# A change to a kernel

A Trainium2 kernel in raw Bass. Each change is traced through the code before it is run; then its result is given, and at the end why.

## The inputs

From the reference program:

~~~python
kernel_name = 'mk_adaln_d1_jaxref_r4_69b49a'
~~~

The reference program's inputs, by name, type and shape:

~~~text
L0_attn_out: float32 [4, 2048, 256]
L0_attn_Ww: float32 [256, 256]
L0_attn_Wr: float32 [256, 256]
L0_attn_decay: float32 [4]
L0_attn_log_alpha: float32 [4]
L0_ffn_w1_w: float32 [1024, 256]
L0_ffn_w1_s: float32 [1024]
L0_ffn_w2_w: float32 [1024, 256]
L0_ffn_w2_s: float32 [1024]
L0_ffn_h1_w: float32 [1024, 1024]
L0_ffn_h1_s: float32 [1024]
L0_ffn_h2_w: float32 [1024, 1024]
L0_ffn_h2_s: float32 [1024]
L0_ffn_w3_w: float32 [256, 1024]
L0_ffn_w3_s: float32 [256]
L0_c: float32 [4, 256]
L0_wmod: float32 [256, 1536]
~~~

## The kernel

This version passes the check below. Parts that the changes do not touch are left out, as marked.

~~~python
from contextlib import ExitStack
import numpy as np
import concourse.bass as bass
from concourse import mybir
F32 = mybir.dt.float32
F32R = mybir.dt.float32r
I32 = mybir.dt.int32
U16 = mybir.dt.uint16
ACT = mybir.ActivationFunctionType
ALU = mybir.AluOpType
AX = mybir.AxisListType
P = 128
B, T, D = 4, 2048, 256
H, DH, C = 4, 64, 64
# ... lines 15 to 18 left out
NP = NB * (H // 2)
STEPS = T // C
TOK = NB * P
# ... lines 22 to 34 left out
UNIT_SLOTS = 2
CO_E, CO_DIST, CO_ID = 0, 1, 2
# ... lines 37 to 40 left out
CO_BLK = CO_MASK + MASKS * C
CO_UP = CO_BLK + 2
CO_TURN = CO_UP + C
# ... lines 44 to 51 stand in the diff
    c = np.zeros((P, CO_N), np.float32)
    p = np.arange(P)[:, None]
    j, i = p % C, np.arange(C)[None, :]
# ... lines 55 to 68 left out
def half(k):
    return slice(C * k, C * k + C)
def adaln_block(nc, x, wts, wv, wr, wmod, cT, scales, s3, decay, const, out):
    with ExitStack() as ctx:
        def sb(name, shape, dt=F32, c=ctx):
            return c.enter_context(nc.sbuf_tensor(name, [P] + list(shape), dt))
        def sem(name):
            return ctx.enter_context(nc.semaphore(name))
        def sems(name, n):
# ... lines 78 to 84 stand in the diff
    with ExitStack() as before:
        w_raw = sb("w_raw", [BLOCKS, P], F32, before)
    w_hi = sb("w_hi", [BLOCKS, P], F32R)
# ... lines 88 to 103 left out
    rT = [sb(f"rT{i}", [NP, 2, C + 1]) for i in range(2)]
    xin = sb("xin", [NB, D])
    last = sb("last", [NB, D])
    slot_low = sb("slot_low", [SLOTS // UNIT_SLOTS])
    any_low = sb("any_low", [1])
    row_low = sb("row_low", [1])
    NPAIR = H // 2
    DEC_PAIR, DEC_ALL, DEC_ALPHA = slice(0, NPAIR), slice(NPAIR, NPAIR + H), slice(NPAIR + H, NPAIR + H + NPAIR)
    with ExitStack() as early:
        wmod_sb = sb("wmod_sb", [KT, 6 * D], F32, early)
        cT_sb = sb("cT_sb", [KT, B], F32, early)
        scT = sb("scT", [KT, B], F32, early)
        scB = sb("scB", [KT, B, C], F32, early)
        s3_sb = sb("s3_sb", [KT], F32, early)
        gate_col = sb("gate_col", [2, KT, B], F32, early)
        sgn = sb("sgn", [2, KT, B], F32, early)
        mag = sb("mag", [2, KT, B], F32, early)
        gate_cols = sb("gate_cols", [2, KT, B, C], F32, early)
        dec = sb("dec", [NPAIR + H + NPAIR], F32, early)
# ... lines 123 to 130 stand in the diff
    x_in, x_next = sem("x_in"), sem("x_next")
# ... lines 132 to 138 stand in the diff
        "spread_done", "mod_full", "gates_spread", "col_full"))
    shift_ready, gates_ready, cols_ready, near_tables, tables_ready, heads_ready, wr_ready = (sem(k) for k in (
        "shift_ready", "gates_ready", "cols_ready", "near_tables", "tables_ready", "heads_ready", "wr_ready"))
    pool_done, cleared, warm_set = sem("pool_done"), sem("cleared"), sem("warm_set")
    ident = con[:, CO_ID:CO_ID + P]
# ... lines 144 to 156 left out
    gram = sb("gram", [2, NP, C])
    intra = [sb(f"intra{i}", [2, NP, C]) for i in range(2)]
    rg = sb("rg", [NP, 2, C])
    near, cross, far = (sb(k, [2, NP, C]) for k in ("near", "cross", "far"))
# ... lines 161 to 188 left out
    ln1_stats, ln1_mv, ln1_ve, ln1_rstd = sem("ln1_stats"), sem("ln1_mv"), sem("ln1_ve"), sem("ln1_rstd")
    h_mid, h_ready, sq_ready, ss_ready = sem("h_mid"), sem("h_ready"), sem("sq_ready"), sem("ss_ready")
    ss_floor, rinv_ready, r_ready, gah_ready, base_ready = (sem(k) for k in (
        "ss_floor", "rinv_ready", "r_ready", "gah_ready", "base_ready"))
    hT_full, hT_ready, rT_full, rT_ready = (sem(k) for k in ("hT_full", "hT_ready", "rT_full", "rT_ready"))
    v_full, v_ready, kg_ready = sem("v_full"), sem("v_ready"), sem("kg_ready")
    keys_in, last_in = sem("keys_in"), sem("last_in")
    gram_full, intra_ready, rg_ready = sem("gram_full"), sem("intra_ready"), sem("rg_ready")
    gram_ready, silu_loaded = sems("gram_ready", 2), sem("silu_loaded")
    near_ready, cross_ready, far_ready = sem("near_ready"), sem("cross_ready"), sem("far_ready")
    low_ready, sub_ready, term_ready = sem("low_ready"), sems("sub_ready", FS), sems("term_ready", FS - 1)
    inv_ready, inv_t_ready, inv_moved, diag_ready = sem("inv_ready"), sem("inv_t_ready"), sem("inv_moved"), sem("diag_ready")
    step_full, step_ready, square_turned, square_ready = (sem(k) for k in (
        "step_full", "step_ready", "square_turned", "square_ready"))
    first_full, first_ready, rest_full = sem("first_full"), sem("first_ready"), sem("rest_full")
    mi_full, mi_ready, own_full, own_ready = sem("mi_full"), sem("mi_ready"), sem("own_full"), sem("own_ready")
    pred_full, inter_full, u_ready, vn_full, vn_ready, ds_full, state_ready = (sem(k) for k in (
        "pred_full", "inter_full", "u_ready", "vn_full", "vn_ready", "ds_full", "state_ready"))
    state_decayed = sem("state_decayed")
    o_state_ready, oT_ready, ao_full, ao_scaled, x1_ready = sem("o_state_ready"), sem("oT_ready"), sem("ao_full"), sem("ao_scaled"), sem("x1_ready")
    ln2_stats, ln2_mv, ln2_ve, ln2_rstd, xn2_ready = (sem(k) for k in (
        "ln2_stats", "ln2_mv", "ln2_ve", "ln2_rstd", "xn2_ready"))
    h2T_full, h2_ready, xh_ready, xl_ready = sem("h2T_full"), sem("h2_ready"), sem("xh_ready"), sem("xl_ready")
    l_full, l_act, l_ready = sems("l_full", 3), sems("l_act", 3), sems("l_ready", 3)
    prod_ready, l1_hi = sem("prod_ready"), sem("l1_hi")
    y_full, y_mid, y_ready = sems("y_full", NB), sems("y_mid", NB), sem("y_ready")
    y_out = sem("y_out")
    y_last = sems("y_last", NB)
    w_in = sem("w_in")
    y_half = sems("y_half", NB)
    layers = [(name, m, 0) for name in ("l1", "l2", "l3") for m in range(HK)]
    late = [("l3", m, 0) for m in range(HK)]
    def listed(first, columns, between):
        items = list(first)
# ... lines 223 to 225 left out
    mixed = listed([("rg", 0, 0), ("start", 0, 1)], late + layers[:2 * HK], {
        ("l3", 0): [("norm2", 0, 0)],
        ("l3", 1): [("values", 0, 1), ("pred", 0, 0), ("gram", 0, 1), ("turn", 0, 0), ("intra", 0, 1), ("u", 0, 0)],
        ("l3", 2): [("fs", 0, 1)],
        ("l3", 3): [("fs", 1, 1)],
        ("l3", 4): [("fs", 2, 1)],
        ("l3", 5): [("ln2", 0, 0), ("fs", 3, 1)],
        ("l3", 6): [("ln2", 1, 0), ("expand", 0, 1)],
        ("l3", 7): [("parts", 0, 0), ("silu", 0, 0), ("y", 0, 0), ("y", 1, 0)],
        ("l1", 7): [("lead", 0, 0), ("far", 0, 1), ("stats", 0, 2)],
# ... lines 236 to 238 left out
        ("l2", 3): [("length", 0, 2)],
        ("l2", 4): [("n", 3, 1), ("state", 0, 0)],
        ("l2", 5): [("unit", 0, 2)],
# ... lines 242 to 261 stand in the diff
        ("l2", 2): [("n", 3, 0), ("round", 5, 0), ("keys", 0, 0), ("square", 0, 1)],
        ("l2", 3): [("solve", 0, 0), ("round", 6, 0), ("length", 0, 1)],
        ("l2", 4): [("old", 0, 0), ("solve", 1, 0), ("round", 7, 0), ("unit", 0, 1)],
        ("l2", 5): [("state", 0, 0), ("round", 8, 0)],
        ("l2", 6): [("round", 9, 0), ("attn_out", 0, 0), ("start", 0, 1), ("rg", 0, 1)],
        ("l2", 7): [("round", 10, 0), ("values", 0, 1), ("norm2", 0, 1), ("gram", 0, 1), ("intra", 0, 1), ("residual", 0, 1)],
    })
    third = listed([], late + layers[:2 * HK], {
        ("l3", 0): [("round", 11, 0), ("fs", 0, 0)],
        ("l3", 1): [("round", 12, 0), ("pred", 0, 0), ("turn", 0, 0), ("u", 0, 0), ("fs", 1, 0)],
        ("l3", 2): [("round", 13, 0), ("fs", 2, 0)],
        ("l3", 3): [("fs", 3, 0)],
        ("l3", 4): [("ln2", 0, 0), ("expand", 0, 0), ("stats", 0, 1)],
        ("l3", 5): [("ln2", 1, 0)],
        ("l3", 6): [("n", 1, 0), ("far", 0, 0), ("norm", 0, 1), ("residual", 0, 1), ("square", 0, 1)],
        ("l3", 7): [("parts", 0, 0), ("silu", 0, 0), ("length", 0, 1), ("n", 2, 0), ("y", 0, 0), ("unit", 0, 1), ("y", 1, 0), ("n", 3, 0)],
        ("l1", 0): [("start", 0, 1)],
        ("l1", 2): [("gram", 0, 1), ("intra", 0, 1)],
        ("l1", 7): [("solve", 0, 0), ("fs", 0, 1), ("fs", 1, 1)],
        ("l2", 0): [("old", 0, 0), ("values", 0, 1), ("keys", 0, 0), ("fs", 2, 1)],
        ("l2", 1): [("solve", 1, 0), ("fs", 3, 1), ("expand", 0, 1), ("stats", 0, 2)],
        ("l2", 2): [("state", 0, 0), ("norm", 0, 2)],
        ("l2", 3): [("far", 0, 1), ("n", 1, 1), ("square", 0, 2)],
        ("l2", 4): [("length", 0, 2), ("attn_out", 0, 0), ("residual", 0, 2)],
# ... lines 286 to 327 left out
    def second_one(a):
        return isinstance(a, int) and a == 1
# ... lines 330 to 335 left out
    def turned_r(a):
        return mlp[1][:] if second_one(a) else duo[0][:, 1, :]
    def grams(a, e):
        bank = mlp[e] if second_one(a) else duo[1][:, e, :]
# ... lines 340 to 354 left out
    def store_last(eng, c):
        for b in range(NB):
            eng.wait_ge(y_last[b], 1)
            eng.dma_start(tokens(out, c, STEPS - 1)[:, b:b + 1, :], y[half(c), b:b + 1, :]).then_inc(y_out, 16)
    with nc.Block() as block:
        @block.sync
        def _(sp):
            def load(parts):
                for dst, blk, count in parts:
                    sp.dma_start(w_full[:, dst:dst + count, :],
                                 wts[blk // SLOT].rearrange("p (b n) -> p b n", n=P)[:, blk % SLOT:blk % SLOT + count, :]).then_inc(w_in, 32 // len(parts))
            def load_layers(m):
                for k in range(HK):
                    if k == 0:
                        after(sp, y_full[NB - 1], m - 1)
                    else:
                        sp.wait_ge(l_full[0], nth(m, k - 1))
                    load([(KT * i, w + KT * k, KT) for i, w in enumerate((BLK_W1, BLK_W2))])
                for k in range(HK):
                    if k == 0:
                        sp.wait_ge(l_full[0], nth(m, HK - 1))
                    else:
                        sp.wait_ge(l_full[1], nth(m, k - 1))
                    load([(0, BLK_H1 + HK * k, HK)])
            def load_late(m):
                for k in range(HK):
                    if k == 0:
                        sp.wait_ge(l_full[1], nth(m, HK - 1))
                    else:
                        sp.wait_ge(l_full[2], nth(m, k - 1))
                    load([(0, BLK_H2 + HK * k, HK)])
            def load_last(m):
                for k in range(NB):
                    if k == 0:
                        sp.wait_ge(l_full[2], nth(m, HK - 1))
                    else:
                        sp.wait_ge(y_full[k - 1], m)
                    load([(0, BLK_W3, SLOT)])
                    sp.wait_ge(y_half[k], m)
# ... lines 394 to 396 left out
            def keys(p):
                kg_rows = kg[p][:].rearrange("p (b q) e d -> p b (q e d)", b=NB)
                for c in range(2):
                    sp.dma_start(kg_rows[C * c + 1:C * c + C], r[C * c:C * c + C - 1]).then_inc(keys_in, 16)
                    sp.dma_start(kg_rows[C * c:C * c + 1], last[C * c:C * c + 1]).then_inc(keys_in, 16)
            def last_token(n):
                sp.wait_ge(keys_in, 64 * (n + 1))
                for c in range(2):
                    sp.dma_start(last[C * c:C * c + 1], r[C * c + C - 1:C * c + C]).then_inc(last_in, 16)
            def move_inverse(a):
                sp.wait_ge(inv_t_ready, a + 1)
                for c in range(2):
                    sp.dma_start(first_inv_t[half(1 - c)], square_t[half(c)]).then_inc(inv_moved, 16)
            def load_tokens(t):
                for c in range(2):
                    sp.dma_start(xin[half(c)], tokens(x, c, t)).then_inc(x_in, 16)
            def attention(a, p):
                sp.wait_ge(base_ready, a + 1)
                if not isinstance(a, int) or a + 1 < STEPS:
                    load_tokens(a + 1)
                sp.wait_ge(r_ready, a + 1)
                keys(p)
                last_token(a)
            def step(general, n, g, items):
                whole = not isinstance(n, int)
                if items is mixed and (whole or n + 1 < STEPS):
                    attention(n + 1, 1 - g)
                if whole or 2 <= n <= STEPS + 1:
# ... lines 425 to 427 left out
                    if items is third:
                        attention(n + 1, 1 - g)
                    if items is mixed and (whole or n + 1 < STEPS):
                        move_inverse(n + 1)
                    if not whole and n == STEPS + 1:
                        store_last(sp, 0)
                    else:
                        sp.wait_ge(y_ready, n - 1)
                        for c in range(2):
                            sp.dma_start(tokens(out, c, n - 2), y[half(c)]).then_inc(y_out, 16)
                if general and (whole or n <= STEPS):
                    load_layers(n)
                if items is second:
                    attention(n + 1, 1 - g)
            sp.dma_start(dec[:], decay).then_inc(decay_in, 16)
            sp.dma_start(con[:, 0:CO_FIRST], const[:, 0:CO_FIRST]).then_inc(first_in, 16)
            load_tokens(0)
# ... lines 445 to 462 stand in the diff
            sp.wait_ge(r_ready, 2)
            keys(1)
            last_token(1)
            sp.wait_ge(flag_set, 1)
            any_bits = sp.value_load(flag_i[0:1, 0:1], min_val=0, max_val=1)
            with sp.If(any_bits > 0):
                program(True)
            with sp.Else():
                program(False)
            sp.wait_ge(y_out, 32 * (STEPS + 1))
        @block.gpsimd
        def _(pool):
# ... lines 475 to 482 left out
            def masked(dst, mask, e):
                return pool.tensor_tensor(dst[:, e].rearrange("p (b q) n -> p b (q n)", b=NB),
                                          gram[:, e].rearrange("p (b q) n -> p b (q n)", b=NB),
                                          level_mask[:, mask, e].rearrange("p q n -> p (q n)").unsqueeze(1).to_broadcast([P, NB, P]), ALU.mult)
            def step(n, g, items):
                def part(name, k, a, p):
                    now = a + 1
                    if name == "round":
                        for u in ROUNDS_POOL.get(k, ()):
                            slot = slice(SLOT * u, SLOT * (u + 1))
                            pool.wait_ge(checked, u // UNIT_SLOTS + 1)
                            pool.tensor_copy(w_hi[:, slot, :], w_raw[:, slot, :]).then_inc(rounded[1], 1)
                    if name == "ready":
# ... lines 496 to 500 left out
                    if name == "residual":
                        if items is alone:
                            pool.wait_ge(gates_ready, NB)
                        if items is opening:
                            pool.wait_ge(xl_ready, n)
                        pool.wait_ge(h_ready, now)
                        after(pool, x1_ready, a - 1)
                        pool.tensor_tensor(base[p][:], h_of(a)[:], ga, ALU.mult).then_inc(gah_ready, 1)
                        pool.wait_ge(gah_ready, now)
                        pool.tensor_tensor(base[p][:], x_of(a)[:], base[p][:], ALU.add).then_inc(base_ready, 1)
                    if name == "rg":
                        if items is alone:
                            pool.wait_ge(heads_ready, 1)
                        pool.wait_ge(rT_ready, now)
                        pool.tensor_tensor(rg[:].rearrange("p (b q) c n -> p b (q c) n", b=NB),
                                           rT[p][:].rearrange("p (b q) c n -> p b (q c) n", b=NB)[:, :, :, 1:C + 1],
                                           head_decay[:].rearrange("p q c n -> p (q c) n").unsqueeze(1).to_broadcast([P, NB, H, C]),
                                           ALU.mult).then_inc(rg_ready, 1)
                    if name == "gram":
# ... lines 520 to 526 left out
                    if name == "l1":
                        pool.wait_ge(l1_hi, nth(n, k))
                        pool.tensor_tensor(act_lo[0][:, k, :], full[k % 3][:], act_hi[0][:, k, :].bitcast(F32), ALU.subtract).then_inc(l_ready[0], 1)
                    if name == "far":
                        if items is alone:
                            pool.wait_ge(inv_ready, now)
                        after(pool, mi_full, a)
                        for e in range(2):
                            ins = masked(far, 2, e)
                        ins.then_inc(far_ready, 1)
                    if (name == "lead" or name == "solve" and k == 0) and items is not alone:
# ... lines 538 to 551 left out
            pool.tensor_scalar(edec[:, 0:NPAIR + H], dec[:, 0:NPAIR + H], -1.0, None, ALU.mult).then_inc(pool_done, 1)
# ... lines 553 to 555 left out
            pool.tensor_tensor(gam[:], con[:, CO_E:CO_E + 1].to_broadcast([P, 2 * NPAIR + H]), edec[:], ALU.pow).then_inc(exp_ready, 1)
            pool.memset(minus_half[:], -0.5).then_inc(pool_done, 1)
            pool.wait_ge(gamma_ready, 2)
            pool.tensor_tensor(powers[:], gam[:, DEC_ALL], con[:, CO_DIST:CO_DIST + 1].to_broadcast([P, H]), ALU.pow).then_inc(pow_ready, 1)
# ... lines 560 to 567 left out
        def _(act):
# ... lines 569 to 575 left out
            def new_values(a):
                act.wait_ge(vn_full, a + 1)
                act.copy(vn[:].rearrange("p q e n -> p (q e n)"), solo[1][:]).then_inc(vn_ready, 1)
            def step(n, g, items):
                def part(name, k, a, p):
                    now = a + 1
                    if name == "check":
                        for i in CHECKS[k]:
                            act.wait_ge(hi_in[i], 16 * UNIT_SLOTS)
                            after(act, checked, i)
                            words = w_raw[:, UNIT_SLOTS * SLOT * i:UNIT_SLOTS * SLOT * (i + 1), :].rearrange("p b n -> p (b n)")
                            act.activation(low_bits[:], low_halves(words), ACT.Copy, accum_out=slot_low[:, i:i + 1]).then_inc(checked, 1)
                    if name == "round":
                        for u in ROUNDS_ACT.get(k, ()):
                            slot = slice(SLOT * u, SLOT * (u + 1))
                            act.wait_ge(checked, u // UNIT_SLOTS + 1)
                            act.copy(w_hi[:, slot, :], w_raw[:, slot, :]).then_inc(rounded[0], 1)
                    if name == "spread":
                        act.wait_ge(gate_done, 5)
                        act.copy(gate_cols[:].rearrange("p g k b n -> p (g k b) n"),
                                 gate_col[:].rearrange("p g k b -> p (g k b)").unsqueeze(2).to_broadcast([P, 2 * KT * B, C])).then_inc(gates_wide, 1)
                    if name == "gates":
                        for b in range(NB):
                            act.wait_ge(gates_spread, b + 1)
                            act.copy(mods[:, b, 2:4, :], mlp[b][:].rearrange("p (k d) -> p k d", k=2)).then_inc(gates_ready, 1)
                        act.wait_ge(cols_ready, 1)
                        act.wait_ge(small_in, 5 * 16)
# ... lines 603 to 608 stand in the diff
                    if name == "gram":
                        act.wait_ge(gram_full, now)
                        after(act, far_ready, a)
                        for e in range(2):
                            act.copy(gram[:, e], grams(a, e)[:, :, 0:C]).then_inc(gram_ready[e], 1)
                    if name == "n" and k == 3:
                        block_diagonal(a)
                    if name == "lead" or name == "solve" and k == 0:
                        act.wait_ge(own_full, now)
                        act.copy(vn[:].rearrange("p q e n -> p (q e n)"), solo[1][:]).then_inc(own_ready, 1)
                        act.wait_ge(mi_full, now)
                        act.activation(mi[:].rearrange("p k n -> p (k n)"), duo[0][:, 1, 2 * NP * HB:4 * NP * HB], ACT.Copy, scale=-1.0).then_inc(mi_ready, 1)
                    if name == "old":
                        act.wait_ge(inter_full, a)
                        act.copy(o_state[:].rearrange("p (b q) n -> p b (q n)", b=NB), duo[1][:, :, NP * DH:2 * NP * DH]).then_inc(o_state_ready, 1)
                    if name == "join" or name == "solve" and k == 1:
                        new_values(a)
                    if name == "ln2":
                        if k == 0:
                            act.wait_ge(h2T_full, n)
                        for b in range(B):
                            cols = slice(k * TOK + b * C, k * TOK + b * C + C)
                            ins = act.activation(h2[:].rearrange("p k b n -> p (k b n)")[:, cols], solo[1][:, cols], ACT.Identity,
# ... lines 632 to 636 left out
                    if name == "l1":
# ... lines 638 to 642 left out
                        for j in ([k - 1] if k > 0 else []) + ([k] if k == HK - 1 else []):
                            act.wait_ge(prod_ready, nth(n, j))
                            act.copy(act_hi[0][:, j, :], full[j % 3][:]).then_inc(l1_hi, 1)
# ... lines 646 to 658 left out
            act.wait_ge(c_in, 16)
            act.activation(scB[:].rearrange("p k b n -> p (k b) n"), cT_sb[:].rearrange("p k b -> p (k b)").unsqueeze(2).to_broadcast([P, KT * B, C]),
                           ACT.Silu).then_inc(spread_done, 1)
# ... lines 662 to 676 stand in the diff
            run(act, step)
            store_last(act, 1)
        @block.vector
        def _(dve):
# ... lines 681 to 691 left out
            def norm(name, nxt):
                a = nxt - 1
                if name == "stats":
                    if second_one(a):
# ... lines 696 to 723 left out
            def first_part(a):
                dve.wait_ge(first_full, a + 1)
                dve.transpose(square_t[:].rearrange("p k n -> p (k n)"), duo[1][:, 0, 0:2 * NP * HB]).then_inc(square_turned, 1)
                dve.tensor_tensor(first_two[:], first_inv_t, of_head(duo[1][:, 0, 2 * NP * HB:4 * NP * HB]), ALU.subtract).then_inc(first_ready, 1)
# ... lines 728 to 731 left out
            def step_part(a):
                dve.wait_ge(step_full, a + 1)
                dve.tensor_copy(step_nt[:].rearrange("p k n -> p (k n)"), duo[0][:, 0, 0:2 * NP * HB])
                dve.transpose(step_n.rearrange("p k n -> p (k n)"), duo[0][:, 0, 0:2 * NP * HB]).then_inc(step_ready, 1)
            def step(n, g, items):
# ... lines 737 to 739 left out
                def part(name, k, a, p):
# ... lines 741 to 743 left out
                    if name == "tables":
                        tables()
                    if name == "heads" and k == 1:
                        heads()
                    if name == "flag":
                        flag(k)
                    if name == "wr":
                        dve.wait_ge(small_in, 5 * 16)
                        for hp in range(NPAIR):
                            a = NPAIR + H + hp
                            ins = dve.tensor_scalar(wr_turned[:, hp, :], wr_turned[:, hp, :], gam[:, a:a + 1], None, ALU.mult)
                        ins.then_inc(wr_ready, 1)
                    if name == "masks":
                        masks()
# ... lines 758 to 764 stand in the diff
                        dve.tensor_copy(rT_cols[:, :, 1:C + 1], turned_r(a).rearrange("p (q n) -> p q n", n=C)).then_inc(rT_ready, 1)
                    if name == "keys":
                        dve.wait_ge(keys_in, 64 * now)
# ... lines 768 to 770 left out
                    if name == "intra":
                        if items is alone:
                            dve.wait_ge(tables_ready, 1)
                        dve.wait_ge(gram_ready[1], now)
                        for e in range(2):
                            ins = dve.tensor_tensor(intra[p][:, e], grams(a, e)[:, :, 1:C + 1], intra_mask[:, e].rearrange("p b q n -> p (b q) n"), ALU.mult)
                        ins.then_inc(intra_ready, 1)
                    if name == "u":
# ... lines 779 to 781 left out
                        dve.tensor_tensor(by_head, by_head, duo[0][:, :, 0:NP * DH].rearrange("p e (q d) -> p e q d", q=NP), ALU.subtract).then_inc(u_ready, 1)
                    if name == "fs" and k == 0:
# ... lines 784 to 845 left out
                    if name == "parts":
                        dve.wait_ge(h2_ready, KT * n)
                        flat = h2[:].rearrange("p k b n -> p k (b n)")
                        dve.tensor_copy(xh[:], flat).then_inc(xh_ready, 1)
                        dve.wait_ge(xh_ready, n)
                        dve.tensor_tensor(xl[:], flat, xh[:].bitcast(F32), ALU.subtract).then_inc(xl_ready, 1)
                    if name == "l1":
# ... lines 853 to 870 left out
                            ins.then_inc(y_last[k], 1)
                        elif k == NB - 1:
                            ins.then_inc(y_ready, 1)
# ... lines 874 to 886 stand in the diff
                        dve.tensor_tensor(intra_mask[:, e, b], near_pow[:, e * NPAIR:(e + 1) * NPAIR, :], up, ALU.mult)
                    ins = dve.tensor_copy(tail_decay[:].rearrange("p (q e) -> p e q", e=2)[:, e, :], near_pow[:, e * NPAIR:(e + 1) * NPAIR, C - 1])
                ins.then_inc(tables_ready, 1)
            def heads():
# ... lines 891 to 897 stand in the diff
                if k == 0:
                    dve.wait_ge(checked, SLOTS // UNIT_SLOTS)
                    dve.tensor_reduce(any_low[:], slot_low[:], AX.X, ALU.max).then_inc(flag_col, 1)
                if k == 1:
                    dve.wait_ge(flag_row, 1)
                    dve.tensor_reduce(row_low[0:1, :], duo[1][0:1, 1, 0:P], AX.X, ALU.max).then_inc(flag_col, 1)
# ... lines 904 to 925 left out
                dve.tensor_tensor(gate_col[:, 1], gate_col[:, 1], s3_sb[:].unsqueeze(2).to_broadcast([P, KT, B]), ALU.mult).then_inc(gate_done, 1)
            dve.wait_ge(exp_ready, 1)
            dve.tensor_scalar(gam[:, 0:NPAIR + H], gam[:, 0:NPAIR + H], 1.0, None, ALU.add).then_inc(gamma_ready, 1)
# ... lines 929 to 936 stand in the diff
            dve.wait_ge(shift_ready, 2)
            norm("norm", 1)
# ... lines 939 to 944 left out
        def _(pe):
            def program(general):
                run(pe, lambda *args: step(general, *args))
            def first_term(m, c, to):
                return pe.matmul(of_head(duo[0][half(to), 0, 0:2 * NP * HB])[:, m, :], cross[half(c), m // NP, m % NP, :], inv[half(c), m, :], start=True, stop=True)
            def square_and_term(m, rows):
                return pe.matmul(duo[1][rows, 0, :].rearrange("p (t k n) -> p t k n", t=2, n=HB)[:, :, m, :], step_nt[rows, m, :],
                                 step_and_inv[rows, :, m, :], start=True, stop=True)
            def inner(m, c):
                return pe.matmul(of_head(duo[0][half(c), 1, 2 * NP * HB:4 * NP * HB])[:, m, :], far[half(c), m // NP, m % NP, :],
                                 diag[half(c), m, HB:C], start=True, stop=True)
            def own(p, m, c):
                e, (b, hp) = m // NP, pair_of[m % NP]
                hd = 2 * hp + e
                return pe.matmul(solo[1][half(c), m % NP * P + DH * e:m % NP * P + DH * e + DH], diag[half(c), m, :],
                                 v[p][half(c), b, hd * DH:(hd + 1) * DH], start=m == 0, stop=m == 2 * NP - 1)
# ... lines 961 to 966 left out
            def warm(count, bank):
                for _ in range(count):
                    pe.matmul(bank, o_state[:, 0, :], o_state[:].rearrange("p q n -> p (q n)"), start=True, stop=True)
            def step(general, n, g, items):
# ... lines 971 to 1049 left out
                def part(name, k, a, p):
                    now = a + 1
                    if name in ("l1", "l2", "l3"):
# ... lines 1053 to 1061 left out
                    if name == "cols" and k == 0:
# ... lines 1063 to 1068 left out
                    if name == "gates":
                        pe.wait_ge(cols_ready, 1)
                        pe.wait_ge(gates_wide, 1)
                        for b in range(NB):
                            for i in range(2 * KT):
                                mm = pe.transpose(mlp[b][:, i * P:(i + 1) * P], gate_cols[:, i // KT, i % KT, 2 * b:2 * b + 2, :].rearrange("p b n -> p (b n)"), ident)
                            mm.then_inc(gates_spread, 1)
                    if name == "warm":
                        warm(k, duo[0][:, 1, :])
                    if name == "flag" and k == 0:
                        pe.wait_ge(flag_col, 1)
                        pe.transpose(duo[1][0:1, 1, 0:P], any_low[:], ident).then_inc(flag_row, 1)
# ... lines 1081 to 1090 stand in the diff
                        if second_one(a):
                            pe.wait_ge(gates_ready, NB)
                        else:
                            after(pe, state_ready, a if items is second else a - 1)
                        h_a, in_h = h_of(a), turned_h(a)
                        for kt in range(KT):
                            for b in range(NB):
                                mm = pe.transpose(in_h[:, (kt * NB + b) * P:(kt * NB + b + 1) * P], h_a[:, b, kt * P:(kt + 1) * P], ident)
                        mm.then_inc(hT_full, 1)
                    if name == ("start_r" if items is alone else "start"):
                        in_r = turned_r(a)
                        pe.wait_ge(r_ready, now)
                        for q, (b, hp) in enumerate(pair_of):
                            mm = pe.transpose(in_r[:, q * P:(q + 1) * P], r[:, b, hp * P:(hp + 1) * P], ident)
                        mm.then_inc(rT_full, 1)
                    if name == "values":
                        if items is alone:
# ... lines 1108 to 1112 left out
                        if items is mixed:
                            pe.wait_ge(rT_ready, n + 1)
# ... lines 1115 to 1119 left out
                    if name == "gram":
                        pe.wait_ge(const_in, 16)
                        pe.wait_ge(rT_ready, now)
# ... lines 1123 to 1129 left out
                    if name == "pred":
                        pe.wait_ge(const_in, 16)
                        pe.wait_ge(hT_ready, now if items is alone else begun(n, items))
                        pe.wait_ge(rT_ready, now if items is alone else begun(n, items))
# ... lines 1134 to 1234 left out
                    if name == "attn_out":
# ... lines 1236 to 1238 left out
                        for b in range(NB):
                            for hp in range(H // 2):
                                mm = pe.matmul(duo[1][:, 0, b * D:(b + 1) * D], o_state[:, b * (H // 2) + hp, :], wr_turned[:, hp, :],
                                               start=hp == 0, stop=hp == H // 2 - 1)
                        mm.then_inc(ao_full, 1)
                    if name == "turn":
                        if items is opening:
                            pe.wait_ge(vn_ready, n)
                        pe.wait_ge(xn2_ready, n)
                        for kt in range(KT):
                            for b in range(NB):
                                mm = pe.transpose(solo[1][:, (kt * NB + b) * P:(kt * NB + b + 1) * P], xn2[:, b, kt * P:(kt + 1) * P], ident)
                        mm.then_inc(h2T_full, 1)
                walk(part, n, g, items)
            def shift(b):
                for k in range(KT):
                    mm = pe.matmul(duo[1][:, b, :], scB[:, k, 2 * b:2 * b + 2, :].rearrange("p b n -> p (b n)"), wmod_sb[:, k, 0:2 * D],
                                   start=k == 0, stop=k == KT - 1)
                mm.then_inc(mod_full, 1)
            pe.wait_ge(warm_set, 1)
            warm(WARM_START, mlp[1][:])
# ... lines 1260 to 1271 stand in the diff
            with pe.Else():
                program(False)
INPUTS = ("x", "wts", "wv", "wr", "wmod", "cT", "scales", "s3", "decay", "const")
# ... lines 1275 to 1305 left out
~~~

## The check

Each version is built for the chip and then run in the instruction-level simulator with its race detector on. The run must end, and the outputs must be finite and agree with the reference within bounds. A version can fail by a data race, a semaphore race, a deadlock, NaN or inf, wrong values, a read of memory that it has not written, or a refusal by the build. The simulator fills memory that was never written with NaN and refuses most reads of bytes that still belong to an earlier tile.

## Change 1, to the kernel above

~~~diff
--- before.py
+++ after.py
@@ -44,8 +44,8 @@
 CO_ROW = CO_TURN + P
 CO_UNIT = CO_ROW + P
 CO_N = CO_UNIT + HB
-CHECKS = {0: (0,), 1: (1,), 2: (2,), 3: (3, 4, 5, 6), 4: (7, 8, 9, 10)}
-WARM_START, WARM_TABLES, WARM_LINK, WARM_JUMP = 3, 2, 1, 2
+CHECKS = {0: (0,), 1: (1, 2), 2: (3,), 3: (4, 5, 6, 7), 4: (8, 9), 5: (10,)}
+WARM_START, WARM_NORM, WARM_COLS, WARM_LINK, WARM_JUMP = 3, 1, 2, 1, 4
 ROUNDS_ACT = {2: (4, 5)} | {3 + k: (6 + k,) for k in range(11)}
 ROUNDS_POOL = {0: (0, 2), 1: (1, 3)} | {5 + k: (17 + k,) for k in range(5)}
 def constants():
@@ -78,7 +78,7 @@
             return [sem(f"{name}{i}") for i in range(n)]
         main(nc, ctx, sb, sem, sems, x, wts, wv, wr, wmod, cT, scales, s3, decay, const, out)
 def main(nc, ctx, sb, sem, sems, x, wts, wv, wr, wmod, cT, scales, s3, decay, const, out):
-    pow_dram = nc.dram_tensor("decay_powers", (H, P), F32, kind="Internal").ap()
+    pow_dram = nc.dram_tensor("decay_powers", (P, H), F32, kind="Internal").ap()
     duo = [ctx.enter_context(nc.psum_tensor(f"duo{i}", [P, 2, 512], F32)) for i in range(2)]
     solo = [ctx.enter_context(nc.psum_tensor(f"solo{i}", [P, 512], F32)) for i in range(2)]
     mlp = [ctx.enter_context(nc.psum_tensor(f"mlp{i}", [P, 512], F32)) for i in range(2)]
@@ -123,8 +123,7 @@
         gam = sb("gam", [NPAIR + H + NPAIR], F32, early)
         edec = sb("edec", [NPAIR + H + NPAIR], F32, early)
         powers = sb("powers", [H], F32, early)
-        pow_row_sb = sb("pow_row_sb", [P], F32, early)
-        hank = sb("hank", [H, C], F32, early)
+        hank = sb("hank", [C, H], F32, early)
         low_bits = sb("low_bits", [UNIT_SLOTS * SLOT * P], F32, early)
     act_hi = [sb(f"act_hi{i}", [HK, TOK], F32R) for i in range(2)]
     act_lo = [sb(f"act_lo{i}", [HK, TOK], F32R) for i in range(2)]
@@ -132,7 +131,7 @@
     decay_in, first_in, const_in, c_in, small_in = sem("decay_in"), sem("first_in"), sem("const_in"), sem("c_in"), sem("small_in")
     wmod_in, hi_in = sems("wmod_in", 2), sems("hi_in", SLOTS // UNIT_SLOTS)
     exp_ready, gamma_ready, pow_ready = sem("exp_ready"), sem("gamma_ready"), sem("pow_ready")
-    pow_turned, pow_row, pow_out, pow_in, pow_full = sem("pow_turned"), sem("pow_row"), sem("pow_out"), sem("pow_in"), sem("pow_full")
+    pow_out, pow_in, pow_full = sem("pow_out"), sem("pow_in"), sem("pow_full")
     gate_done, gates_wide = sem("gate_done"), sem("gates_wide")
     rounded, checked, flag_col, flag_row, flag_set = sems("rounded", 2), sem("checked"), sem("flag_col"), sem("flag_row"), sem("flag_set")
     spread_done, mod_full, gates_spread, col_full = (sem(k) for k in (
@@ -242,20 +241,19 @@
         ("l2", 6): [("attn_out", 0, 0), ("residual", 0, 2)],
     })
     alone = [(*item, 0) if len(item) == 2 else item for item in (
-        ("check", 0), ("start", 0), ("warm", WARM_TABLES), ("tables", 0), ("start_r", 0), ("masks", 0), ("ready", 0), ("check", 1), ("gram", 0),
-        ("heads", 0), ("check", 2), ("values", 0), ("cols", 0), ("check", 3), ("intra", 0), ("fs", 0), ("fs", 1), ("fs", 2), ("fs", 3), ("expand", 0), ("far", 0),
+        ("check", 0), ("warm", WARM_NORM), ("start", 0), ("warm", WARM_NORM), ("tables", 0), ("start_r", 0), ("masks", 0), ("ready", 0), ("check", 1), ("gram", 0),
+        ("heads", 0), ("check", 2), ("values", 0), ("cols", 0), ("warm", WARM_COLS), ("check", 3), ("intra", 0), ("fs", 0), ("fs", 1), ("fs", 2), ("fs", 3), ("expand", 0), ("far", 0),
         ("heads", 1), ("n", 1), ("stats", 0, 1), ("warm", WARM_LINK), ("n", 2), ("cols", 1), ("warm", WARM_LINK), ("n", 3), ("spread", 0),
         ("round", 0), ("round", 1), ("warm", WARM_LINK), ("norm", 0, 1), ("keys", 0), ("wr", 0), ("square", 0, 1), ("length", 0, 1),
         ("solve", 0), ("gates", 0), ("solve", 1), ("start", 0, 1), ("check", 4), ("residual", 0), ("state", 0), ("unit", 0, 1), ("attn_out", 0),
-        ("start_r", 0, 1), ("values", 0, 1), ("gram", 1, 1), ("pred", 0, 1), ("rg", 0, 1))]
+        ("start_r", 0, 1), ("gram", 1, 1), ("check", 5), ("values", 0, 1), ("pred", 0, 1))]
     opening = [(*item, 0) for item in (
-        ("norm2", 0), ("turn", 0), ("flag", 0), ("intra", 0), ("flag", 1), ("ln2", 0), ("ln2", 1), ("u", 0), ("parts", 0), ("residual", 0),
-        ("round", 2), ("silu", 0), ("fs", 0))]
+        ("norm2", 0), ("turn", 0), ("flag", 0), ("ln2", 0), ("ln2", 1), ("fs", 0), ("flag", 1), ("warm", WARM_JUMP), ("sweep", 1), ("parts", 0), ("intra", 0), ("u", 0),
+        ("residual", 0), ("rg", 0), ("round", 2), ("silu", 0))]
     second = listed([], layers[:2 * HK], {
-        ("l1", 0): [("sweep", 1, 0)],
-        ("l1", 2): [("sweep", 2, 0)],
-        ("l1", 4): [("sweep", 3, 0)],
-        ("l1", 6): [("sweep", 4, 0)],
+        ("l1", 0): [("sweep", 2, 0)],
+        ("l1", 2): [("sweep", 3, 0)],
+        ("l1", 4): [("sweep", 4, 0)],
         ("l1", 7): [("sweep", 5, 0), ("sweep", 6, 0), ("expand", 0, 0), ("far", 0, 0)],
         ("l2", 0): [("round", 3, 0), ("n", 1, 0), ("stats", 0, 1)],
         ("l2", 1): [("round", 4, 0), ("n", 2, 0), ("norm", 0, 1)],
@@ -445,18 +443,18 @@
             sp.dma_start(con[:, CO_FIRST:CO_N], const[:, CO_FIRST:CO_N]).then_inc(const_in, 16)
             sp.dma_start(wmod_sb[:, :, 2 * D:6 * D], wmod[:, :, 2 * D:6 * D]).then_inc(wmod_in[1], 16)
             for i in range(SLOTS // UNIT_SLOTS):
-                if i >= 2:
-                    sp.wait_ge(hi_in[i - 2], 16 * UNIT_SLOTS)
+                if i >= 3:
+                    sp.wait_ge(hi_in[i - 3], 16 * UNIT_SLOTS)
                 for u in range(UNIT_SLOTS * i, UNIT_SLOTS * (i + 1)):
                     sp.dma_start(w_raw[:, SLOT * u:SLOT * (u + 1), :].rearrange("p b n -> p (b n)"), wts[u]).then_inc(hi_in[i], 16)
                 if i == 1:
                     for c in range(2):
                         sp.dma_start(y[half(c)], tokens(x, c, 1)).then_inc(x_next, 16)
-                if i == 4:
+                if i == 6:
                     sp.wait_ge(cleared, 1)
                     sp.wait_ge(r_ready, 1)
                     keys(0)
-                if i == 6:
+                if i == 8:
                     last_token(0)
             sp.wait_ge(base_ready, 1)
             load_tokens(2)
@@ -603,6 +601,11 @@
                     if name == "start":
                         act.wait_ge(hT_full, now)
                         act.copy(hT[:].rearrange("p k b n -> p (k b n)"), turned_h(a)).then_inc(hT_ready, 1)
+                    if name == "start_r" and second_one(a):
+                        act.wait_ge(rT_full, now)
+                        rT_cols, last_cols = (rT[i][:].rearrange("p q c n -> p (q c) n") for i in (p, 1 - p))
+                        act.copy(rT_cols[:, :, 0:1], last_cols[:, :, C:C + 1])
+                        act.copy(rT_cols[:, :, 1:C + 1], turned_r(a).rearrange("p (q n) -> p q n", n=C)).then_inc(rT_ready, 1)
                     if name == "values":
                         act.wait_ge(v_full, now)
                         act.copy(v[p][:].rearrange("p b n -> p (b n)"), solo[0][:]).then_inc(v_ready, 1)
@@ -662,15 +665,15 @@
             act.activation(scT[:], cT_sb[:], ACT.Silu).then_inc(spread_done, 1)
             for dst, src in ((s3_sb[:], s3), (scale_sb[:], scales), (wv_sb[:], wv)):
                 act.dma_start(dst, src).then_inc(small_in, 16)
-            act.wait_ge(pow_row, 1)
-            act.dma_start(pow_dram, pow_row_sb[0:H, :]).then_inc(pow_out, 16)
+            act.wait_ge(pow_ready, 1)
+            act.dma_start(pow_dram, powers[:]).then_inc(pow_out, 16)
             act.wait_ge(mod_full, 2)
             act.copy(sa[:, 1, :], duo[1][:, 1, 0:D])
             act.activation(ca1[:, 1, :], duo[1][:, 1, D:2 * D], ACT.Identity, bias=1.0).then_inc(shift_ready, 1)
             act.wait_ge(pow_out, 16)
             for c in range(2):
-                shifted = bass.AP(pow_dram.tensor, pow_dram.offset, [[1, C], [P, H], [1, C]])
-                act.dma_start(hank[half(c)], shifted).then_inc(pow_in, 16)
+                shifted = bass.AP(pow_dram.tensor, pow_dram.offset, [[H, C], [1, C * H]])
+                act.dma_start(hank[half(c)].rearrange("p n h -> p (n h)"), shifted).then_inc(pow_in, 16)
             for c in range(2):
                 act.dma_start(wr_turned[half(c)], wr[half(1 - c)]).then_inc(small_in, 16)
             first_step(step)
@@ -758,7 +761,7 @@
                     if name == "cols" and k == 1:
                         columns()
                         gates()
-                    if name == ("start_r" if items is alone else "start"):
+                    if name == ("start_r" if items is alone else "start") and not second_one(a):
                         dve.wait_ge(rT_full, now)
                         rT_cols, before = (rT[i][:].rearrange("p q c n -> p (q c) n") for i in (p, 1 - p))
                         dve.tensor_copy(rT_cols[:, :, 0:1], before[:, :, C:C + 1])
@@ -874,13 +877,13 @@
                 walk(part, n, g, items)
             def tables():
                 dve.wait_ge(pow_full, 1)
-                near_pow = solo[0][:, 0:H * C].rearrange("p (k n) -> p k n", n=C)
+                near_pow = solo[0][:, 0:H * C].rearrange("p (n k) -> p k n", k=H)
                 for k in range(MASKS):
                     m = con[:, CO_MASK + k * C:CO_MASK + (k + 1) * C]
                     ins = dve.tensor_tensor(level_mask[:, k].rearrange("p e q n -> p (e q) n"), near_pow, m.unsqueeze(1).to_broadcast([P, H, C]), ALU.mult)
                 ins.then_inc(near_tables, 1)
             def masks():
-                near_pow = solo[0][:, 0:H * C].rearrange("p (k n) -> p k n", n=C)
+                near_pow = solo[0][:, 0:H * C].rearrange("p (n k) -> p k n", k=H)
                 up = con[:, CO_UP:CO_UP + C].unsqueeze(1).to_broadcast([P, NPAIR, C])
                 for e in range(2):
                     for b in range(NB):
@@ -891,7 +894,7 @@
                 dve.wait_ge(pow_full, 2)
                 for e in range(2):
                     for c in range(2):
-                        row_pow = solo[1][half(e), e * NPAIR * C:(e + 1) * NPAIR * C].rearrange("p (q n) -> p q n", n=C)
+                        row_pow = solo[1][half(e), 0:H * C].rearrange("p (n k) -> p k n", k=H)[:, e * NPAIR:(e + 1) * NPAIR, :]
                         ins = dve.tensor_copy(head_decay[half(e), :, c, :], row_pow)
                 ins.then_inc(heads_ready, 1)
             def flag(k):
@@ -929,8 +932,6 @@
             dve.wait_ge(gamma_ready, 1)
             dve.reciprocal(gam[:, 0:NPAIR + H], gam[:, 0:NPAIR + H]).then_inc(gamma_ready, 1)
             norm("stats", 1)
-            dve.wait_ge(pow_turned, 1)
-            dve.tensor_copy(pow_row_sb[0:H, :], solo[1][0:H, 0:P]).then_inc(pow_row, 1)
             dve.wait_ge(mod_full, 1)
             dve.tensor_copy(sa[:, 0, :], duo[1][:, 0, 0:D])
             dve.tensor_scalar(ca1[:, 0, :], duo[1][:, 0, D:2 * D], 1.0, None, ALU.add).then_inc(shift_ready, 1)
@@ -1081,10 +1082,10 @@
                     if name == "tables":
                         pe.wait_ge(pow_in, 32)
                         pe.wait_ge(const_in, 16)
-                        flat = hank[:].rearrange("p h n -> p (h n)")
+                        flat = hank[:].rearrange("p n h -> p (n h)")
                         pe.matmul(solo[0][:, 0:H * C], con[:, CO_TURN:CO_TURN + P], flat, start=True, stop=True).then_inc(pow_full, 1)
                     if name == "heads" and k == 0:
-                        flat = hank[:].rearrange("p h n -> p (h n)")
+                        flat = hank[:].rearrange("p n h -> p (n h)")
                         pe.matmul(solo[1][:, 0:H * C], con[:, CO_ROW:CO_ROW + P], flat, start=True, stop=True).then_inc(pow_full, 1)
                     if name == "start":
                         pe.wait_ge(h_ready, now)
@@ -1260,12 +1261,9 @@
             pe.wait_ge(spread_done, 1)
             pe.wait_ge(wmod_in[0], 16)
             shift(0)
-            pe.wait_ge(pow_ready, 1)
-            pe.transpose(solo[1][0:H, 0:P], powers[:], ident).then_inc(pow_turned, 1)
             shift(1)
             first_step(lambda *args: step(False, *args))
             pe.wait_ge(flag_set, 1)
-            warm(WARM_JUMP, duo[1][:, 1, :])
             any_bits = pe.value_load(flag_i[0:1, 0:1], min_val=0, max_val=1)
             with pe.If(any_bits > 0):
                 program(True)
~~~

### Trace

1. Hunks in order.
- CHECKS is regrouped over units 0 to 10 with a group 5. WARM_TABLES is replaced by WARM_NORM and WARM_COLS; WARM_JUMP is 4.
- `pow_dram` becomes (P, H), `hank` becomes [C, H], and `pow_row_sb`, `pow_turned` and `pow_row` go.
- `alone` gains warms and check 5 and loses `("rg", 0, 1)`. `opening` moves `fs`, `intra`, `u`, and gains `("warm", WARM_JUMP)`, `("sweep", 1)` and `("rg", 0)`. `second` shifts its sweeps.
- The sync weight loads are throttled at i-3; `keys(0)` moves to i == 6, `last_token(0)` to i == 8.
- ACT does `start_r` for a == 1; DVE skips it.
- ACT stores `powers` directly and loads `hank` with a new pattern.
- DVE reads solo[0] and solo[1] in "(n k)" order. The turned-powers copy and the PE transpose go.
- The warm-up into `duo[1][:, 1, :]` after `flag_set` goes.

2. CHECKS: is every unit covered, in order? The groups give 0; 1, 2; 3; 4 to 7; 8, 9; 10, in the order 0 to 5 in `alone`. `after(act, checked, i)` therefore meets counts 0 to 10, and `dve.wait_ge(checked, SLOTS // UNIT_SLOTS)` sees 11 before the flag in `opening`. The early pool rounds need at most `3 // 2 + 1` = 2. ACT's round 2 needs 3. All are reached.

3. Sync loads: can ACT wait on a load that is held back by ACT? Units 6 and 7 come after `sp.wait_ge(r_ready, 1)`, which comes from the first norm, ahead of check 3. Unit 8 comes after `keys_in` reaches 64, four DMAs of 16, and those need only `r` and `last`. Check 4 comes much later. Unit 10 is issued before the `base_ready` wait. No printed wait closes a cycle.

4. Powers: does `hank` still hold the same numbers? DRAM row j, head h sits at 4j + h. `[[H, C], [1, C * H]]` reads partition p, element 4n + h at 4p + 4n + h, which is row p + n, head h. The largest row is 63 + 63 = 126, below 128. The matmul carries columns 4n + h into solo[0], and `rearrange("p (n k) -> p k n", k=H)` recovers head k, column n. The solo[1] view then slices heads e*NPAIR onward, as before. ACT waits `pow_ready` before the store and `pow_out` 16 before the load, which is the completion wait the Trainium skill's DMA page asks for between dependent DMAs. The waits and increments of `pow_turned` and `pow_row` leave as pairs.

5. ACT `start_r` at a == 1: it waits `rT_full` 2, reads `turned_r(1)` = mlp[1], and copies column C of rT[0] into column 0 of rT[1]. Who orders rT[0]? DVE wrote it with `rT_ready` 1. PE waited for `rT_ready` 1 in the gram of a == 0, ahead of its second rT transposes, so `rT_full` 2 carries that order. Count 2 comes from ACT only after count 1. mlp[1] held gate values; ACT itself copied them out in `gates`, before this part on its own queue. The reads are fp32 from PSUM into SBUF, legal for ACT.

6. Pool `rg` in `opening`: it does not wait on `heads_ready` any more, since that wait is under `items is alone`. Does something else order `head_decay`? The pool's `residual` stands just before it and does `pool.wait_ge(xl_ready, n)`. DVE gives that in `parts`, after `heads` on the same strict FIFO. So `head_decay` is complete before `rg` reads it. Whether a PE consumer of `rg` sits inside the `alone` `pred` is in left-out lines and cannot be decided. `inter` appears in `duo[1][:, :, NP * DH:2 * NP * DH]`, a region that `first_part` still reads during the inverse, which suggests a later place.

7. The new warms in `alone`. The PE part is `warm(k, duo[0][:, 1, :])`, with each matmul start=True over 512 columns, and no wait. The first two precede the first `start_r`, when the bank has no live data. WARM_COLS follows `gram`, in which PE waited `rT_ready` 1, so DVE has finished reading `turned_r(0)` = `duo[0][:, 1, :]`. Where `cols` 0 writes is left out, though the earlier kernel already put a WARM_LINK between `cols` 0 and `cols` 1 in the same bank.

8. The new warm in `opening`: is `duo[0]` bank 1 free there? `alone` ends with `("pred", 0, 1)`, the prediction for a == 1. Its consumer is `u` in `opening`: `duo[0][:, :, 0:NP * DH].rearrange(...)`. The middle colon takes both banks, and NP*DH = 4*64 = 256 columns of each. So bank 1, columns 0 to 255, is live from `pred` until `u`. `pred` has no other reader printed.

9. The two queues. PE: `pred`, `turn` (waits `xn2_ready`), `flag` 0 (waits `flag_col` 1), then four warm matmuls over bank 1. DVE: `norm2`, `flag` 0, `fs` 0, `flag` 1 (waits `flag_row` 1), `sweep` 1, `parts` (waits `h2_ready`), `intra`, `u`. What could hold PE until `u` has read? It would have to be `u_ready` or something later; neither `turn` nor `flag` 0 waits for it, and the warm part waits for nothing. Does `fs` 0 on PE wait for `u`? PE has no `fs` part, so nothing holds it there.

10. Is the other direction ordered, warm before `u`? The warm matmuls carry no increment. The last PE signal before them that DVE consumes is `flag_row`, on an earlier instruction, and `pred_full` is earlier still. The printed PE parts after the warm give none that `u` waits on. So PE's write and DVE's read of `duo[0][:, 1, 0:256]` are unordered. The PSUM page of the Trainium skill also makes overlapping access by TensorE and VectorE to one bank and quadrant a collision. In all likelihood the four matmuls run first, since DVE still has `sweep` 1, `parts` and `intra` ahead; `u` would then subtract a product of `o_state` in place of the prediction in bank 1, which is the heads of e == 1.

11. The old warm was harmless because it wrote `duo[1][:, 1, :]` after `flag_set`, by which time DVE had read the flag row. The moved one inherits the bank hard-wired in the `warm` part.

12. Weighing: the `hank` layout, the checks, the ACT `start_r` and the pool `rg` close on printed lines. The `opening` warm does not: it overwrites live predictions with no semaphore against the read in `u`. The unordered pair exists on every schedule, so the race detector is expected to report it first. Wrong values would be the consequence if it were not reported.

Verdict before the run: it fails with a data race (chance of passing: 6 in 100).

### Result

The version failed with a data race.

~~~text
PsumBankConflict: PSUM bank conflict (core 0): DVE READ(duo0) and the earlier PE WRITE(duo0) both use PSUM bank 1, partitions 0-31, and nothing orders them: the earlier instruction is PE instruction #285 and engine DVE is only synchronized with PE instructions through #281.
Prior Instruction I-11174 :  PE Matmult out=[dt.float32@duo0_set+512:[[1024, 128], [1, 512]]] in=[dt.float32@o_state_set:[[512, 128], [1, 512]], dt.float32@o_state_set:[[512, 128], [1, 128]]] start_tensor_calc=True stop_tensor_calc=True tile_size=(128, 128) tile_position=(0, 0) 
Current Instruction I-6918 : DVE TensorTensor wait:S[pred_full]>=1 out=[dt.float32@v1_set:[[512, 128], [64, 2], [128, 4], [1, 64]]] in=[dt.float32@v1_set:[[512, 128], [64, 2], [128, 4], [1, 64]], dt.float32@duo0_set:[[1024, 128], [512, 2], [1, 256]]] op=AluOpType.subtract  update:S[u_ready]++1
~~~

## Trying a fix

Steps 8 to 10 found it: PE #285 is a `WARM_JUMP` matmul over `duo0` bank 1; DVE's `u` is only synchronized through #281. `solo[0]` needs only ACT's second `values` copy awaited; waiting for `u_ready` here likely closes a cycle.

~~~diff
--- before.py
+++ after.py
@@ -1076,5 +1076,7 @@
                             mm.then_inc(gates_spread, 1)
                     if name == "warm":
-                        warm(k, duo[0][:, 1, :])
+                        if items is opening:
+                            pe.wait_ge(v_ready, 2)
+                        warm(k, solo[0][:] if items is opening else duo[0][:, 1, :])
                     if name == "flag" and k == 0:
                         pe.wait_ge(flag_col, 1)
~~~

The opening warm no longer touches the live prediction. ACT gives `v_ready` 2 after copying `solo[0]`, ahead of its opening parts, and its `v_full` producer precedes the warm on PE, so the wait should neither race nor close a cycle. A left-out user of `solo[0]`, or a fault in the moved `sweep` or `rg` hidden behind the first message, remains possible, but a pass is more likely. Chance of passing: 77 in 100.

The patched version passed the check.

The pass bears out that the bank was the fault, and the patch cures it: the warm stays in `opening`, off the unread prediction. That nothing else uses `solo[0]` there was a guess at left-out lines; no race was reported, but the patched version was not run on a chip. The added wait for `v_ready` 2 orders ACT's read of `solo[0]` before the warm; it is no wait for `u`, so the change of bank is what removes the reported pair. The try's remark that a wait for `u_ready` likely closes a cycle does not hold: at `u` DVE is synchronized with PE only through #281, before all four warm matmuls, so `u` needs nothing from PE at or after the warm. Such a wait was not tested. The old place after `flag_set`, writing `duo[1][:, 1, :]`, is another candidate, untested.

## Why change 1 failed

A PE write with start=True replaces the elements that it writes, here all 512 columns of the bank, so it has to come after the last read of the old result there. That follows from the code, and the Trainium skill's PSUM page adds that two engines on one bank and quadrant need ordering.

In the original kernel the `alone` warms used `duo[0][:, 1, :]` while no prediction was live, and the jump warm had a bank of its own choice.

A chip could be harmed too. PE writes land in issue order after `pred`, so `u` could read warm products or collide (not run).

The trace in hindsight. The trace's forecast was right, by the real cause; steps 8 to 10 decided it. Step 10's claim about PE parts after the warm rested on left-out lines; the message's synchronization point settles it.

Step 3 is false twice, harmlessly. "Units 6 and 7 come after `sp.wait_ge(r_ready, 1)`": the wait stands after the loads of i == 6, so unit 7 is the first behind it. "Unit 8 comes after `keys_in` reaches 64": `last_token(0)` follows the loads of i == 8, so unit 9 is the first.

Step 6 stands as far as the check goes: the patched version has no `heads_ready` wait in `opening` and passed, so the order without that wait was enough for the race detector.

To carry over. When a filler PE write such as a warm-up matmul is moved in a schedule, list which PSUM bank holds a result not yet read at the new place, and look for a wait, direct or through other engines, that puts its last read before the write.
